# Transformer layer: attention over convolved keys, then a quantised feed-forward block

A Trainium2 kernel in raw Bass, and a series of changes to it. Each change is traced through the code, then its result is given.

The kernel runs in three stages, `project`, `attention` and `finish`, each programming the engines separately and ordering them with counting semaphores. In `attention`, 32 query blocks of 512 rows are handled in 32 steps each: four groups of four heads, times eight key tiles. The tensor engine issues `first` products `LEAD` steps ahead, from which the vector engine takes row maxima; `rows` transposes their negatives and the sync queue's `load_max` copies them into an extra row of each half of `q_s`. `score` writes a ring of three `score_ps` banks, the scalar engine exponentiates them into two `probs` buffers, and `weigh` accumulates a group's eight steps in `pv_ps`, which is copied to `o_sb` and stored. The sync queue also refills `q_s` for each block and `k_s` and `v_s` for each batch, counted by `q_loaded` and `kv_loaded`; `m_loaded` counts the `load_max` copies.

## The inputs

The reference program's inputs, by name, type and shape:

~~~text
L0_attn_x: float32 [8, 2048, 256]
L0_attn_q_w: float32 [256, 256]
L0_attn_q_b: float32 [256]
L0_attn_k_w: float32 [256, 256]
L0_attn_k_b: float32 [256]
L0_attn_v_w: float32 [256, 256]
L0_attn_v_b: float32 [256]
L0_attn_conv_w: float32 [256, 1, 3]
L0_attn_conv_b: float32 [256]
L0_attn_out_w: float32 [256, 256]
L0_attn_out_b: float32 [256]
L0_ffn_ln_gamma: float32 [256]
L0_ffn_ln_beta: float32 [256]
L0_ffn_fc1_q: int32 [256, 1024]
L0_ffn_fc1_scales: float32 [2, 1024]
L0_ffn_fc1_bias: float32 [1024]
L0_ffn_fc2_q: int32 [1024, 256]
L0_ffn_fc2_scales: float32 [8, 256]
L0_ffn_fc2_bias: float32 [256]
~~~

## The kernel

This version passes the check below. Parts that the changes do not touch are left out, as marked.

~~~python
from contextlib import ExitStack
import concourse.bass as bass
from concourse import mybir
F32 = mybir.dt.float32
F32R = mybir.dt.float32r
I32 = mybir.dt.int32
ALU = mybir.AluOpType
ACT = mybir.ActivationFunctionType
AX = mybir.AxisListType
P = 128
B, N, C = 8, 2048, 256
H, D = 16, 16
NK = N // 2
F = 1024
QB = 512
NB = B * N // QB
BPB = N // QB
CC = C // P
FC = F // P
TT = QB // P
KB = QB // 2
KT = NK // P
G = 4
HG = H // G
KROWS = 3 * D
HALF = P // 2
VC = 2 * D
DEN = NB * H // P
STEPS = G * KT
LEAD = 12
EARLY = 5
EPS = 1e-5
QB_C, KB_C, VB_C, CB_C, GA_C, BE_C, CW_C, B1_C = 0, 2, 4, 6, 8, 10, 12, 18
NCOLS = B1_C + FC
OB_R, B2_R, S1_R, S2_R = 0, C, 2 * C, 2 * C + CC * F
NROWS = S2_R + FC * C
def build_layer(nc, x, x_c, wq_t, wk_t, wv_t, wo_t, w1_q, w2_q, cols, rows, out):
    x_blk = x.rearrange("(n t p) c -> n p t c", t=TT, p=P)
    out_blk = out.rearrange("(n t p) c -> n p t c", t=TT, p=P)
    scratch = lambda name, shape: nc.dram_tensor(name, shape, F32, kind="Internal").ap()
    q_hi_d, q_lo_d = scratch("q_hi_d", [NB, C, QB]), scratch("q_lo_d", [NB, C, QB])
    k_hi_d, k_lo_d = scratch("k_hi_d", [B, C, NK]), scratch("k_lo_d", [B, C, NK])
    v_d = scratch("v_d", [B, P, G, KT * HG * D])
    x_cols = x_c.rearrange("b (c p) n -> b p c n", p=P)
    o_d = scratch("o_d", [NB, H, VC, QB])
# ... lines 46 to 48 left out
    with ExitStack() as whole:
        keep = lambda name, shape, dt=F32: whole.enter_context(nc.sbuf_tensor(name, shape, dt))
# ... lines 51 to 60 left out
        with ExitStack() as until_finish:
            room = lambda name, shape, dt=F32: until_finish.enter_context(nc.sbuf_tensor(name, shape, dt, side="right"))
# ... lines 63 to 65 left out
            q_loaded = [until_finish.enter_context(nc.semaphore(f"q_loaded{g}")) for g in range(G)]
            kv_loaded = [until_finish.enter_context(nc.semaphore(f"kv_loaded{g}")) for g in range(G)]
            w_int, w_s = room("w_int", [P, CC, F], I32), room("w_s", [P, CC, F])
            w1_f = room("w1_f", [P, CC, F])
            first_ps = [until_finish.enter_context(nc.psum_tensor(f"first_ps{i}", [P, 2, NK // 2], F32)) for i in range(2)]
            half_max = [room(f"half_max{i}", [P, 2, 2 * TT, 2]) for i in range(2)]
            first_mm, first_used = (until_finish.enter_context(nc.semaphore(n)) for n in ("first_mm", "first_used"))
            w_loaded = until_finish.enter_context(nc.semaphore("w_loaded"))
            with ExitStack() as until_attention:
                wq, wk, wv = (until_attention.enter_context(nc.sbuf_tensor(n, [P, CC, C], F32, side="right")) for n in ("wq", "wk", "wv"))
                project(nc, locals())
            two = range(2)
            mark = lambda name: whole.enter_context(nc.semaphore(name))
# ... lines 79 to 89 left out
                mark(n) for n in ("x1_up", "x1b_up", "hid_up", "ht_mm", "hhi_up", "hlo_up"))
            attention(nc, locals())
        finish(nc, locals())
def stage(nc):
    ctx = ExitStack()
    sb = lambda name, shape, dt=F32: ctx.enter_context(nc.sbuf_tensor(name, shape, dt))
    ps = lambda name, shape: ctx.enter_context(nc.psum_tensor(name, shape, F32))
    sem = lambda name: ctx.enter_context(nc.semaphore(name))
    return ctx, sb, ps, sem
def load_q(sp, e, n, g):
    for h in range(2):
        for r, src in enumerate((e["q_hi_d"], e["q_hi_d"], e["q_lo_d"])):
            heads = src[n][g * HG * D:(g + 1) * HG * D, :].rearrange("(a h d) t -> h d a t", h=2, d=D)
            at = h * HALF + r * D
            sp.dma_start(e["q_s"][g][at:at + D, :, :].bitcast(F32), heads[h]).then_inc(e["q_loaded"][g], 16)
def load_kv(sp, e, b, g):
    for h in range(2):
        for r, src in enumerate((e["k_hi_d"], e["k_lo_d"], e["k_hi_d"])):
            heads = src[b][g * HG * D:(g + 1) * HG * D, :].rearrange("(a h d) t -> h d a t", h=2, d=D)
            at = h * HALF + r * D
            sp.dma_start(e["k_s"][g][at:at + D, :, :].bitcast(F32), heads[h]).then_inc(e["kv_loaded"][g], 16)
    vs = e["v_d"][b][:, g, :].rearrange("p (a d) -> p a d", d=D)
    sp.dma_start(e["v_s"][g][:, :, :, :].rearrange("p t h c -> p (t h) c")[:, :, 0:D], vs).then_inc(e["kv_loaded"][g], 16)
def load_rows(sp, e, n, j):
    sp.dma_start(e["x_res"][j][:, :, :], e["x_blk"][n]).then_inc(e["in_loaded"][j], 16)
    for c in range(CC):
        heads = slice(c * P // D, (c + 1) * P // D)
        sp.dma_start(e["num"][j][:, c, :], e["o_d"][n][heads, 0:D, :]).then_inc(e["in_loaded"][j], 16)
def load_rden(sp, e, n, j):
    for c in range(CC):
        heads = slice(c * P // D, (c + 1) * P // D)
        each_row = e["rden_d"][n][heads, :].unsqueeze(1).to_broadcast([P // D, D, QB])
        sp.dma_start(e["rden"][j][:, c, :], each_row).then_inc(e["in_loaded"][j], 16)
def load_w1(pool, e):
    pool.dma_start(e["w_int"][:, :, :], e["w1_q"].rearrange("(a p) n -> p a n", p=P)).then_inc(e["w_loaded"], 16)
    for c in range(CC):
        scales = e["rows"][:, S1_R + c * F:S1_R + (c + 1) * F]
        pool.dma_start(e["w_s"][:, c, :], scales.to_broadcast([P, F])).then_inc(e["w_loaded"], 16)
def load_w2(pool, e):
    pool.dma_start(e["w_int"][:, :, :].rearrange("p c n -> p (c n)").rearrange("p (a n) -> p a n", n=C),
                 e["w2_q"].rearrange("(a p) n -> p a n", p=P)).then_inc(e["w_loaded"], 16)
    for c in range(CC):
        scales = e["rows"][:, S2_R + c * F:S2_R + (c + 1) * F]
        pool.dma_start(e["w_s"][:, c, :], scales.to_broadcast([P, F])).then_inc(e["w_loaded"], 16)
def project(nc, e):
# ... lines 135 to 140 left out
    with ctx:
# ... lines 142 to 168 left out
        ST = 5 * 16
        CU = 2 * CC
        block = ctx.enter_context(nc.Block())
        def each_block(eng, body):
            with eng.Fori(0, B - 1) as b:
                for j in range(BPB):
                    body(b, j)
            for j in range(BPB):
                body(B - 1, j)
        @block.sync
        def _(sp):
            def load(b, j):
                sp.dma_start(x_t[j][:, :, :], x_cols[b][:, :, j * QB:(j + 1) * QB]).then_inc(x_loaded[j], 16)
            def store(b, j):
# ... lines 183 to 185 left out
                sp.wait_ge(v_up, done)
                sp.wait_ge(begun, 1)
                by_row = lambda a: a.rearrange("(c p) n -> p c n", p=P)
                sp.dma_start(by_row(q_hi_d[m]), q_hi[i][:, :, :].bitcast(F32)).then_inc(stored[i], 16)
# ... lines 190 to 212 left out
            with sp.Fori(0, B - 1) as b:
                for j in range(BPB):
                    m = BPB * b + j
                    sp.wait_ge(q_mm, 1 + CC * m + 2 * CC)
                    sp.wait_ge(begun, 1)
                    sp.wait_ge(conv_up, 1 + CU * m + (2 * CU if j + 1 < BPB else CU))
                    sp.wait_ge(begun, 1)
                    load(b + 1, j)
                    store(b, j)
# ... lines 222 to 233 left out
            for i in two:
                sp.wait_ge(stored[i], 1 + ST * NB // 2)
        @block.tensor
        def _(pe):
            def products(b, j):
                m, i = BPB * b + j, j % 2
                pe.wait_ge(x_loaded[j], 16 * (b + 1))
                for h in range(CC):
                    pe.wait_ge(q_up, CC * m + h + 1)
                    for c in range(CC):
                        last = pe.matmul(q_ps[h][:, :], wq[:, c, h * P:(h + 1) * P], x_t[j][:, c, :],
                                         start=c == 0, stop=c == CC - 1)
                    last.then_inc(q_mm, 1)
                pe.wait_ge(conv_up, 1 + CU * m + CU)
                pe.wait_ge(k_up, 1 + CC * m)
                for h in range(CC):
                    for c in range(CC):
                        last = pe.matmul(k_ps[:, h, :], wk[:, c, h * P:(h + 1) * P], conv[i][:, c, :],
                                         start=c == 0, stop=c == CC - 1)
                last.then_inc(k_mm, 1)
                pe.wait_ge(v_up, 3 + 2 * m)
                for t in range(KB // P):
                    for c in range(CC):
                        last = pe.matmul(v_ps[:, t, :], conv[i][:, c, t * P:(t + 1) * P], wv[:, c, :],
                                         start=c == 0, stop=c == CC - 1)
                last.then_inc(v_mm, 1)
            pe.wait_ge(wqkv_loaded, 3 * 16)
            each_block(pe, products)
            def bias_rows():
                pe.wait_ge(consts, 3)
                pe.wait_ge(ob_loaded, 2 * 16)
                pe.wait_ge(vb_up, CC)
                pe.wait_ge(q_up, CC * NB + CC)
                pe.matmul(bias_ps[:, 1, :], half[:, :], row[:, B2_R:B2_R + C], start=True, stop=True).then_inc(bias_up, 1)
                for c in range(CC):
                    pe.matmul(bias_ps[:, 0, :], vb_wide[:, c, :], wo[:, c, :], start=c == 0, stop=False)
                pe.matmul(bias_ps[:, 0, :], ones[0:1, :], row[:, OB_R:OB_R + C], start=False, stop=True).then_inc(bias_up, 1)
            pe.wait_ge(q_loaded[0], 6 * 16)
            pe.wait_ge(kv_loaded[0], 7 * 16)
            for part in range(EARLY):
                t, a = part // 2, part % 2
                for keys in two:
                    if part > 0:
                        pe.wait_ge(first_used, 2 * (part - 1) + keys + 1)
                    for h in two:
                        at = slice(h * HALF, h * HALF + KROWS)
                        last = pe.matmul(first_ps[keys][:, h, :], q_s[0][at, a, t * P:(t + 1) * P],
                                         k_s[0][at, a, keys * 512:(keys + 1) * 512], start=True, stop=True)
                    last.then_inc(first_mm, 1)
                if part == 0:
                    bias_rows()
            pe.sem_inc(first_used, 2)
        @block.scalar
        def _(act):
            def products_out(b, j):
                m, i = BPB * b + j, j % 2
                act.wait_ge(lo_up, 1 + 2 * m)
                for h in range(CC):
                    act.wait_ge(q_mm, 1 + CC * m + h + 1 + CC)
                    nc.scalar.activation(q_f[i][:, h, :], q_ps[h][:, :], ACT.Identity,
                                         bias=qb_scaled[:, h:h + 1], scale=float(D) ** -0.5).then_inc(q_up, 1)
                act.wait_ge(k_mm, m + 1)
                for h in range(CC):
                    nc.scalar.activation(k_f[i][:, h, :], k_ps[:, h, :], ACT.Identity,
                                         bias=col[:, KB_C + h:KB_C + h + 1]).then_inc(k_up, 1)
                act.wait_ge(stored[i], 1 + BPB * ST // 2 * b + ST * (j // 2))
                act.wait_ge(v_mm, 1 + m + 2)
                nc.scalar.activation(v_f[i][:, :, :, :].rearrange("p g t x -> p t g x"),
                                     v_ps[:, :, :].rearrange("p t (g x) -> p t g x", g=G), ACT.Copy).then_inc(v_up, 2)
            act.sem_inc(q_up, CC)
            act.wait_ge(qb_up, 1)
            each_block(act, products_out)
        @block.vector
        def _(dve):
# ... lines 308 to 330 left out
            def upper_halves(b, j):
                m, i = BPB * b + j, j % 2
                dve.wait_ge(stored[i], 1 + BPB * ST // 2 * b + ST * (j // 2))
                dve.wait_ge(q_up, CC * m + 2 * CC)
                dve.tensor_copy(q_hi[i][:, :, :], q_f[i][:, :, :]).then_inc(hi_up, 1)
                dve.wait_ge(k_up, 1 + CC * m + CC)
                dve.tensor_copy(k_hi[i][:, :, :], k_f[i][:, :, :]).then_inc(hi_up, 1)
            for g in range(G):
                dve.memset(v_s[g][:, :, :, :], 1.0).then_inc(ones_up, 1)
            dve.wait_ge(col_loaded, 16)
            dve.tensor_scalar(qb_scaled[:, :], col[:, QB_C:QB_C + CC], float(D) ** -0.5, None, ALU.mult).then_inc(qb_up, 1)
            dve.wait_ge(consts, 3)
            for c in range(CC):
# ... lines 344 to 354 left out
            for part in range(EARLY):
                t, a = part // 2, part % 2
                for keys in two:
                    dve.wait_ge(first_mm, 2 * part + keys + 1)
                    dve.reduce_max(half_max[0][:, :, a * TT + t, keys], first_ps[keys][:, :, :], AX.X).then_inc(first_used, 1)
            dve.wait_ge(bias_up, 2)
# ... lines 361 to 386 left out
def attention(nc, e):
# ... lines 388 to 399 left out
    with ctx:
        two, groups = range(2), range(G)
        RING = 3
        probs = [sb(f"probs{i}", [P, HG, QB]) for i in two]
        SQ = 32
# ... lines 405 to 408 left out
        score_ps = [ps(f"score_ps{i}", [P, QB]) for i in range(RING)]
        pv_ps = ps("pv_ps", [P, QB])
        m_loaded = [sem(f"m_loaded{g}") for g in groups]
        o_stored = [sem(f"o_stored{i}") for i in two]
        maxed, blank, row_up = (sem(n) for n in ("maxed", "neg_max_blank", "row_up"))
        scored, exped, pv_done, o_up = (sem(n) for n in ("scored", "exped", "pv_done", "o_up"))
        den_loaded, rden_up, rden_stored = sem("early_den_loaded"), sem("early_rden_up"), sem("early_rden_stored")
        begun = sem("sp_begun2")
        w_up, w_used, b1_mm, b1_up = sem("w_up"), sem("w_used"), sem("b1_mm"), sem("b1_up")
        QL, KVL, ML, OS = 6 * 16, 7 * 16, 2 * (P // SQ) * 16, 16
        half_rows = range(2)
        LD = (1 + 2 * CC) * 16
        ROWS_AT = STEPS - 7
        warm = sb("warm", [P, 1])
        FIRSTS = 2 * STEPS * NB
        TURN = (2 * KT - LEAD) % KT
        SKIP = 1
        def bank(s, u):
            return score_ps[(4 * s + u) % RING]
        assert (4 * STEPS + SKIP) % RING == 0
        block = ctx.enter_context(nc.Block())
        @block.sync
        def _(sp):
            def load_max(n, g):
                sp.wait_ge(row_up, 1 + G * n + g + 1)
                sp.wait_ge(begun, 1)
                for h in half_rows:
                    at = h * HALF + KROWS
                    row = q_s[g][at:at + 1, :, :].rearrange("p a (t q) -> p (a t) q", t=TT)
                    for k in range(P // SQ):
                        square = max_row[g % 2][k * SQ + h * 2 * TT:k * SQ + (h + 1) * 2 * TT, :]
                        sp.dma_start(row[:, :, k * SQ:(k + 1) * SQ].bitcast(F32), square).then_inc(m_loaded[g], 16)
            def one_block(n, refill, next_kv):
                for g in groups:
                    if g + 1 < G:
                        load_max(n, g + 1)
                    elif refill:
                        load_max(n + 1, 0)
                    if refill:
                        if next_kv is None:
                            sp.wait_ge(scored, 4 * (STEPS * n + KT * (g + 1)))
                        else:
                            sp.wait_ge(pv_done, STEPS * n + KT * (g + 1) + 2)
                            sp.wait_ge(begun, 1)
                            load_kv(sp, e, next_kv, g)
                            sp.wait_ge(kv_loaded[g], KVL * (next_kv + 1))
                        sp.wait_ge(begun, 1)
                        load_q(sp, e, n + 1, g)
                    if not refill and g == G - 2:
                        sp.wait_ge(rden_up, 1)
                        sp.dma_start(all_rdens[0], dens[0][:, :]).then_inc(rden_stored, 16)
                        sp.wait_ge(rden_stored, 16)
                        for i in two:
                            load_rden(sp, e, i, i)
                    sp.wait_ge(o_up, 1 + G * n + g + 1)
                    sp.wait_ge(begun, 1)
                    heads = o_d[n][g * HG:(g + 1) * HG, :, :].rearrange("h c t -> (h c) t")
                    sp.dma_start(heads, o_sb[g % 2][:, :]).then_inc(o_stored[g % 2], 16)
            sp.sem_inc(begun, 1)
            for given in (*o_stored, *m_loaded, o_up, row_up, ht_mm, hlo_up, r1_up, x1b_up, hid_up):
                sp.sem_inc(given, 1)
            load_max(0, 0)
            for g in groups[2:]:
                load_kv(sp, e, 0, g)
                load_q(sp, e, 0, g)
            with sp.Fori(0, B - 1) as b:
                for j in range(BPB):
                    one_block(BPB * b + j, True, b + 1 if j == BPB - 1 else None)
            for j in range(BPB - 1):
                one_block(BPB * (B - 1) + j, True, None)
            for i in two:
                sp.wait_ge(o_stored[i], 1 + OS * (DEN - 1) * P // H * G // 2)
            for k in range(DEN - 1):
                sp.dma_start(dens[k][:, :], all_dens[k]).then_inc(den_loaded, 16)
            for i in two:
                load_rows(sp, e, i, i)
            one_block(NB - 1, False, None)
            sp.wait_ge(rden_up, DEN - 1)
            for k in range(1, DEN - 1):
                sp.dma_start(all_rdens[k], dens[k][:, :]).then_inc(rden_stored, 16)
            sp.wait_ge(rden_stored, 16 * (DEN - 1))
            for i in two:
                sp.wait_ge(o_stored[i], 1 + OS * NB * G // 2)
        @block.tensor
        def _(pe):
            def first(n, part, u):
                g, r = part // KT % G, part % KT
                n1 = n + part // STEPS
                keys, h = u // 2, u % 2
                if r == 0 and u == 0:
                    pe.wait_ge(q_loaded[g], QL * (n1 + 1))
                    if isinstance(n1, int) and n1 == 0:
                        pe.wait_ge(kv_loaded[g], KVL)
                t, a = r // 2, r % 2
                if h == 0:
                    pe.wait_ge(first_used, 2 * (STEPS * n + part) + keys + 1)
                at = slice(h * HALF, h * HALF + KROWS)
                done = pe.matmul(first_ps[keys][:, h, :], q_s[g][at, a, t * P:(t + 1) * P],
                                 k_s[g][at, a, keys * 512:(keys + 1) * 512], start=True, stop=True)
                if h == 1:
                    done.then_inc(first_mm, 1)
            def score(n, s, u, more):
                n, s = (n + 1, 0) if s == STEPS else (n, s)
                g, t, a, h = s // KT, s % KT, u // 2, u % 2
                if t == 0 and u == 0:
                    pe.wait_ge(m_loaded[g], 1 + ML * (n + 1))
                skipped = SKIP if s == 0 and u < RING - SKIP else 0
                pe.wait_ge(exped, 4 * (STEPS * n + s) + u + 1 + skipped)
                at = slice(h * HALF, h * HALF + KROWS + 1)
                pe.matmul(bank(s, u)[:, :], k_s[g][at, a, t * P:(t + 1) * P],
                          q_s[g][at, a, :], start=True, stop=True).then_inc(scored, 1)
            def weigh(n, s):
                g, t = s // KT, s % KT
                if t == 0:
                    pe.wait_ge(o_up, 1 + G * n + g)
                pe.wait_ge(exped, 4 * (STEPS * n + s + 1) + RING)
                for h in range(HG):
                    last = pe.matmul(pv_ps[h * VC:(h + 1) * VC, :], v_s[g][:, t, h, :], probs[s % 2][:, h, :],
                                     start=t == 0, stop=t == KT - 1)
                last.then_inc(pv_done, 1)
            def again(s, keys):
                if s == STEPS - LEAD and keys == 0:
                    pe.wait_ge(first_used, FIRSTS + 2)
                for h in range(2):
                    at = slice(h * HALF, h * HALF + KROWS)
                    pe.matmul(first_ps[1][:, h, :], q_s[G - 1][at, 0, 0:P], k_s[G - 1][at, 0, keys * 512:(keys + 1) * 512],
                              start=True, stop=True)
            def first_rows(t):
                if t == 0:
                    pe.wait_ge(attn_up, 1)
                    pe.wait_ge(first_used, FIRSTS + 1)
                for c in range(CC):
                    last = pe.matmul(first_ps[0][:, t // 2, t % 2 * C:(t % 2 + 1) * C], num[0][:, c, t * P:(t + 1) * P],
                                     wo[:, c, :], start=c == 0, stop=c == CC - 1)
                if t % 2:
                    last.then_inc(proj_mm, 1)
            def hidden_bias():
                pe.wait_ge(w_used, 1)
                pe.wait_ge(first_used, FIRSTS + 2)
                for f in range(FC):
                    for c in range(CC):
                        last = pe.matmul(first_ps[1][:, 0, f:f + 1], w1_f[:, c, f * P:(f + 1) * P],
                                         col[:, BE_C + c:BE_C + c + 1], start=c == 0, stop=c == CC - 1)
                last.then_inc(b1_mm, 1)
            def first_hidden():
                pe.wait_ge(b1_up, 1)
                pe.wait_ge(hid_up, 1 + TT)
                for c in range(CC):
                    for t in range(TT):
                        last = pe.transpose(first_ps[1][:, c, t * P:(t + 1) * P], hid[:, t, c * P:(c + 1) * P], ident[:, :])
                    last.then_inc(ht_mm, 1)
            def one_block(n, more):
                for s in range(STEPS):
                    ahead = more or s + LEAD < STEPS
                    follow = more or s + 1 < STEPS
                    if follow:
                        score(n, s + 1, 0, more)
                        score(n, s + 1, 1, more)
                    if ahead:
                        first(n, s + LEAD, 0)
                        first(n, s + LEAD, 1)
                    else:
                        again(s, 0)
                    if follow:
                        score(n, s + 1, 2, more)
                    if ahead:
                        first(n, s + LEAD, 2)
                        first(n, s + LEAD, 3)
                    else:
                        again(s, 1)
                    if follow:
                        score(n, s + 1, 3, more)
                    weigh(n, s)
                    if not more and ROWS_AT <= s < ROWS_AT + TT:
                        first_rows(s - ROWS_AT)
            pe.sem_inc(exped, RING)
            for part in range(EARLY, LEAD):
                for u in range(4):
                    first(0, part, u)
            for u in range(4):
                score(0, 0, u, True)
            with pe.Fori(0, NB - 1) as n:
                one_block(n, True)
            one_block(NB - 1, False)
            hidden_bias()
            first_hidden()
        @block.scalar
        def _(act):
            def exps(n, s):
                n, s = (n + 1, 0) if s == STEPS else (n, s)
                k = STEPS * n + s
                act.wait_ge(pv_done, k + 1)
                for u in range(HG):
                    act.wait_ge(scored, 4 * k + u + 1)
                    nc.scalar.activation(probs[s % 2][:, u, :], bank(s, u)[:, :], ACT.Exp).then_inc(exped, 1)
            def one_block(n, more):
                for s in range(STEPS):
                    if more or s + 1 < STEPS:
                        exps(n, s + 1)
                    if s % KT == KT - 1:
                        g = s // KT
                        act.wait_ge(o_stored[g % 2], 1 + OS * 2 * n + OS * (g // 2))
                        act.wait_ge(pv_done, STEPS * n + s + 1 + 2)
                        nc.scalar.activation(o_sb[g % 2][:, :], pv_ps[:, :], ACT.Copy).then_inc(o_up, 1)
            act.sem_inc(pv_done, 2)
            exps(0, 0)
            with act.Fori(0, NB - 1) as n:
                one_block(n, True)
            one_block(NB - 1, False)
            act.wait_ge(shifted[1], 1)
            for t in range(TT):
                nc.scalar.activation(hid[:, t, :], x1[:, t, :], ACT.Identity, bias=shift[1][:, t:t + 1],
                                     scale=rstd[1][:, t:t + 1]).then_inc(hid_up, 1)
            for c in range(CC):
                act.wait_ge(ht_mm, 1 + c + 1)
                nc.scalar.activation(h_hi[:, c, :], first_ps[1][:, c, :], ACT.Copy).then_inc(hhi_up, 1)
            nc.scalar.activation(warm[:, :], ident[:, 0:1], ACT.Silu)
        @block.vector
        def _(dve):
            def maxima(n, part):
                g, r = part // KT % G, part % KT
                t, a = r // 2, r % 2
                for keys in half_rows:
                    dve.wait_ge(first_mm, 2 * (STEPS * n + part) + keys + 1)
                    dve.reduce_max(half_max[g % 2][:, :, a * TT + t, keys], first_ps[keys][:, :, :], AX.X)\
                        .then_inc(first_used, 1)
                if r == KT - 1:
                    dve.wait_ge(first_used, 2 * (STEPS * n + part + 1) + 2)
                    halves = half_max[g % 2][:, :, :, :].rearrange("p h c k -> p (h c) k")
                    dve.tensor_reduce(neg_max[g % 2][:, 0:TT * HG], halves, AX.X, ALU.max, negate=True)\
                        .then_inc(maxed, 1)
            def rows(n, s):
                g = (s - TURN) // KT + 1
                n, g = (n + 1, 0) if g == G else (n, g)
                slot, full = (g - 2, n + 1) if g >= 2 else (g + 2, n)
                dve.wait_ge(m_loaded[slot], 1 + ML * full)
                dve.wait_ge(maxed, G * n + g + 1)
                dve.transpose(max_row[g % 2][:, :], neg_max[g % 2][:, :].bitcast(F32)).then_inc(row_up, 1)
            def first_statistics(k, src):
                for t in range(TT):
                    dve.bn_stats(stats[k][:, t, :], src[:, t, :]).then_inc(st[k], 1)
                dve.drain()
                for t in range(TT):
                    dve.bn_aggr(mv[k][:, t, :], stats[k][:, t, :]).then_inc(st[k], 1)
                dve.wait_ge(st[k], 2 * TT)
                dve.tensor_scalar(var_e[k][:, :], mv[k][:, :, 1], EPS, None, ALU.add).then_inc(st[k], 1)
            def one_block(n, more):
                for s in range(STEPS):
                    if more or s + LEAD < STEPS:
                        maxima(n, s + LEAD)
                    if s % KT == TURN and (more or s + KT < STEPS):
                        rows(n, s)
            for i in two:
                dve.memset(neg_max[i][:, :].bitcast(F32), 0.0).then_inc(blank, 1)
            dve.wait_ge(blank, 2)
            for part in range(EARLY, LEAD):
                maxima(0, part)
                if part - LEAD == TURN - KT:
                    rows(0, part - LEAD)
            with dve.Fori(0, NB - 1) as n:
                one_block(n, True)
            one_block(NB - 1, False)
            dve.wait_ge(den_loaded, 16 * (DEN - 1))
            for k in range(DEN - 1):
                dve.reciprocal(dens[k][:, :], dens[k][:, :]).then_inc(rden_up, 1)
            dve.wait_ge(xob_up, 1)
            for a in two:
                dve.wait_ge(proj_mm, a + 1)
                dve.tensor_tensor(r1[:, 2 * a:2 * a + 2, :], first_ps[0][:, a, :].rearrange("p (t c) -> p t c", c=C),
                                  x_res[0][:, 2 * a:2 * a + 2, :], ALU.add).then_inc(r1_up, 1)
            dve.wait_ge(r1_up, 1 + 2)
            first_statistics(0, r1)
            dve.wait_ge(pw[0], 1)
            for t in range(TT):
                dve.tensor_scalar(x1[:, t, :], r1[:, t, :], mv[0][:, t, 0:1], rstd[0][:, t:t + 1],
# ... lines 684 to 696 left out
        def _(pool):
            pool.wait_ge(scored, 4 * STEPS)
            load_w1(pool, e)
            pool.wait_ge(w_loaded, 3 * 16)
# ... lines 701 to 717 left out
            FH = FC // CC
# ... lines 719 to 744 left out
def finish(nc, e):
# ... lines 746 to 755 left out
    with ctx:
        two = range(2)
        RING = FC
        UNROLL = 4
# ... lines 760 to 776 left out
        LD = (1 + 2 * CC) * 16
        SN = 2 * TT + 1
        LAST = NB + 1
        TURNS = (NB - 4) // UNROLL
        block = ctx.enter_context(nc.Block())
        class Round:
            def __init__(self, i, k):
                self.i, self.k, self.n = i, k, UNROLL * i + 2 + k
            def has(self, d):
                return not isinstance(self.i, int) or 0 <= self.n + d < NB
            def buf(self, d, count=2):
                return (2 + self.k + d) % count
            def pair(self, d):
                return 2 * self.i + (2 + self.k + d) // 2
        def rounds(eng, body, behind_two=lambda: None):
            for n in range(2):
                body(Round(0, n - 2))
            behind_two()
            with eng.Fori(0, TURNS) as i:
                for k in range(UNROLL):
                    body(Round(i, k))
            for n in range(2 + UNROLL * TURNS, LAST + 1):
                body(Round(TURNS, n - 2 - UNROLL * TURNS))
        @block.sync
        def _(sp):
            def body(r):
                n = r.n
                if r.has(0) and r.has(2):
                    sp.wait_ge(r1_up, 2 * n + 3)
                    sp.wait_ge(sp_begun, 1)
                    load_rows(sp, e, n + 2, r.buf(2))
                    load_rden(sp, e, n + 2, r.buf(2))
                if r.has(-2):
                    sp.wait_ge(y_up, 1 + TT * n - TT)
                    sp.wait_ge(sp_begun, 1)
                    sp.dma_start(out_blk[n - 2], y_out[r.buf(-2)][:, :, :]).then_inc(out_stored[r.buf(-2)], 16)
# ... lines 813 to 816 left out
            def last_rden():
                sp.wait_ge(rden_up, 1)
                sp.dma_start(all_rdens[DEN - 1], dens[:, :]).then_inc(rden_stored, 16)
                sp.wait_ge(rden_stored, 16)
            rounds(sp, body, last_rden)
            for j in two:
                sp.wait_ge(out_stored[j], 1 + 16 * NB // 2)
        @block.tensor
        def _(pe):
            def project_out(n, j):
                pe.wait_ge(attn_up, n + 1)
                pe.wait_ge(r1_up, 1 + 2 * n)
                for t in range(TT):
                    for c in range(CC):
                        last = pe.matmul(proj_ps[t // 2][:, t % 2, :], num[j][:, c, t * P:(t + 1) * P], wo[:, c, :],
                                         start=c == 0, stop=c == CC - 1)
                    if t % 2:
                        last.then_inc(proj_mm, 1)
            def turn_hidden(n):
                pe.wait_ge(hid_up, 1 + TT * n + TT)
                pe.wait_ge(hlo_up, 1 + CC * n)
                for c in range(CC):
                    for t in range(TT):
                        last = pe.transpose(ht_ps[c][:, t * P:(t + 1) * P], hid[:, t, c * P:(c + 1) * P], ident[:, :])
                    last.then_inc(ht_mm, 1)
            def fc1(n, f):
                if f == 0:
                    pe.wait_ge(hlo_up, 1 + CC * n + CC)
                pe.wait_ge(act_up, FC * n + f + 1)
                cut = slice(f * P, (f + 1) * P)
                pairs = [(w, h, c) for c in range(CC) for w, h in ((w1_hi, h_hi), (w1_lo, h_hi), (w1_hi, h_lo))]
                for i, (w, h, c) in enumerate(pairs):
                    last = pe.matmul(fc1_ps[f % 2][:, :], w[:, c, cut], h[:, c, :], start=i == 0,
                                     stop=i == len(pairs) - 1)
                last.then_inc(fc1_mm, 1)
            def fc2(n, j, part):
                if part == 0:
                    pe.wait_ge(alo_up, FC * n + FC + RING)
                    pe.wait_ge(r3_up, 1 + 2 * n)
                t, half = part // 2, part % 2
                cut = slice(t * P, (t + 1) * P)
                for f in range(half * FC // 2, (half + 1) * FC // 2):
                    for i, (a, w) in enumerate(((a_hi, w2_hi), (a_hi, w2_lo), (a_lo, w2_hi))):
                        last = pe.matmul(fc2_ps[t // 2][:, t % 2, :], a[j][:, f, cut], w[:, f, :],
                                         start=f == 0 and i == 0, stop=f == FC - 1 and i == 2)
                if part % 4 == 3:
                    last.then_inc(fc2_mm, 1)
            def body(r):
                n = r.n
                for f in range(FC):
                    if r.has(0):
                        fc1(n, f)
                    if f == 0 and r.has(1):
                        project_out(n + 1, r.buf(1))
                    if f == FC - 1 and r.has(1):
                        turn_hidden(n + 1)
                    if r.has(-1):
                        for part in {FC - 2: (), FC - 1: (FC - 2, FC - 1)}.get(f, (f,)):
                            fc2(n - 1, r.buf(-1), part)
# ... lines 876 to 878 left out
        @block.scalar
        def _(act):
            def hidden_hi(n):
                act.wait_ge(fc1_mm, 1 + FC * n)
                for c in range(CC):
                    act.wait_ge(ht_mm, 1 + CC * n + c + 1)
                    nc.scalar.activation(h_hi[:, c, :], ht_ps[c][:, :], ACT.Copy).then_inc(hhi_up, 1)
            def silu(n, f):
                act.wait_ge(alo_up, FC * n + f + 1)
                act.wait_ge(fc1_mm, 1 + FC * n + f + 1)
                nc.scalar.activation(act_f[f % RING][:, :], fc1_ps[f % 2][:, :], ACT.Silu,
                                     bias=b1[:, f:f + 1]).then_inc(act_up, 1)
            def normalise(n, k, src, dst, up):
                act.wait_ge(shifted[k], n + 1)
                for t in range(TT):
                    nc.scalar.activation(dst[:, t, :], src[:, t, :], ACT.Identity, bias=shift[k][:, t:t + 1],
                                         scale=rstd[k][:, t:t + 1]).then_inc(up, 1)
            def body(r):
                n = r.n
                for f in range(FC):
                    if r.has(0):
                        silu(n, f)
                    if f == 2 and r.has(-2):
                        act.wait_ge(out_stored[r.buf(-2)], 1 + 16 * r.pair(-2))
                        normalise(n - 2, 2, r3, y_out[r.buf(-2)], y_up)
                    if f == 4 and r.has(1):
                        act.wait_ge(ht_mm, 1 + CC * n + CC)
                        normalise(n + 1, 1, x1, hid, hid_up)
                if r.has(1):
# ... lines 908 to 912 left out
        def _(dve):
            def statistics(n, k, src):
                for t in range(TT):
                    dve.bn_stats(stats[k][:, t, :], src[:, t, :]).then_inc(st[k], 1)
                dve.drain()
                for t in range(TT):
                    dve.bn_aggr(mv[k][:, t, :], stats[k][:, t, :]).then_inc(st[k], 1)
                dve.wait_ge(st[k], SN * n + 2 * TT)
                dve.tensor_scalar(var_e[k][:, :], mv[k][:, :, 1], EPS, None, ALU.add).then_inc(st[k], 1)
            def mean_shift(n, k):
                dve.wait_ge(pw[k], n + 1)
                dve.scalar_tensor_tensor(out=shift[k][:, :], in0=mv[k][:, :, 0], scalar=-1.0, in1=rstd[k][:, :],
                                         op0=ALU.mult, op1=ALU.mult).then_inc(shifted[k], 1)
            def normalise_1(n):
                dve.wait_ge(pw[0], n + 1)
                dve.wait_ge(hid_up, 1 + TT * n)
                for t in range(TT):
                    dve.tensor_scalar(x1[:, t, :], r1[:, t, :], mv[0][:, t, 0:1], rstd[0][:, t:t + 1],
                                      ALU.subtract, ALU.mult).then_inc(x1_up, 1)
            def residual_1(n, j):
                dve.wait_ge(xob_up, n + 1)
                for a in two:
                    dve.wait_ge(proj_mm, 2 * n + a + 1)
                    dve.tensor_tensor(r1[:, 2 * a:2 * a + 2, :], proj_ps[a][:, :, :], x_in[j][:, 2 * a:2 * a + 2, :],
                                      ALU.add).then_inc(r1_up, 1)
            def residual_3(n, slot):
                dve.wait_ge(x1b_up, 1 + n + 1)
                dve.wait_ge(y_up, 1 + TT * n)
                for a in two:
                    dve.wait_ge(fc2_mm, 2 * n + a + 1 + 3)
                    dve.tensor_tensor(r3[:, 2 * a:2 * a + 2, :], fc2_ps[a][:, :, :],
                                      x1_b2[slot][:, 2 * a:2 * a + 2, :], ALU.add).then_inc(r3_up, 1)
            def hidden_lo(n):
                for c in range(CC):
                    dve.wait_ge(hhi_up, CC * n + c + 1)
                    dve.tensor_tensor(h_lo[:, c, :], ht_ps[c][:, :], h_hi[:, c, :].bitcast(F32), ALU.subtract)\
                        .then_inc(hlo_up, 1)
            def upper(n, j, f):
                if f == 0:
                    dve.wait_ge(fc2_mm, 2 * n + 1)
                dve.wait_ge(act_up, FC * n + f + 3)
                dve.tensor_copy(a_hi[j][:, f, :], act_f[f % RING][:, :]).then_inc(ahi_up, 1)
            def body(r):
                n = r.n
# ... lines 957 to 988 left out
            def last_rden():
                dve.wait_ge(den_loaded, 16)
                dve.reciprocal(dens[:, :], dens[:, :]).then_inc(rden_up, 1)
# ... lines 992 to 994 left out
            def root(n, k):
                pool.wait_ge(st[k], SN * (n + 1))
                pool.tensor_tensor(rstd[k][:, :], var_e[k][:, :], minus_half[:, :], ALU.pow).then_inc(pw[k], 1)
            def lower(n, j, f):
                pool.wait_ge(ahi_up, FC * n + f + 1)
                pool.tensor_tensor(a_lo[j][:, f, :], act_f[f % RING][:, :], a_hi[j][:, f, :].bitcast(F32), ALU.subtract)\
                    .then_inc(alo_up, 1)
# ... lines 1002 to 1029 left out
def kernel(L0_attn_x, L0_attn_q_w, L0_attn_q_b, L0_attn_k_w, L0_attn_k_b, L0_attn_v_w, L0_attn_v_b, L0_attn_conv_w,
# ... lines 1031 to 1035 left out
    def by_channel(v):
        return np.asarray(v).reshape(-1, P).T
# ... lines 1038 to 1053 left out
    args = {k: nc.dram_tensor(k + "_in", v.shape, mybir.dt.from_np(v.dtype), kind="ExternalInput").ap()
            for k, v in arrays.items()}
    out = nc.dram_tensor("y_out_d", (B * N, C), F32, kind="ExternalOutput").ap()
# ... lines 1057 to 1060 left out
~~~

## The check

Each version is built for the chip and then run in the instruction-level simulator with its race detector on. The run must end, and the outputs must be finite and agree with the reference within bounds. A version can fail by a data race (a PSUM bank conflict among them), a semaphore race, a deadlock, NaN or inf, wrong values, a read of memory that it has not written, or a refusal by the build. The simulator fills memory that was never written with NaN and refuses most reads of bytes that still belong to an earlier tile.

## Change 1, to the kernel above

~~~diff
--- before.py
+++ after.py
@@ -507,8 +507,8 @@
                                  k_s[g][at, a, keys * 512:(keys + 1) * 512], start=True, stop=True)
                 if h == 1:
                     done.then_inc(first_mm, 1)
-            def score(n, s, u, more):
-                n, s = (n + 1, 0) if s == STEPS else (n, s)
+            def score(n, s, u):
+                n, s = (n + 1, s - STEPS) if s >= STEPS else (n, s)
                 g, t, a, h = s // KT, s % KT, u // 2, u % 2
                 if t == 0 and u == 0:
                     pe.wait_ge(m_loaded[g], 1 + ML * (n + 1))
@@ -517,15 +517,18 @@
                 at = slice(h * HALF, h * HALF + KROWS + 1)
                 pe.matmul(bank(s, u)[:, :], k_s[g][at, a, t * P:(t + 1) * P],
                           q_s[g][at, a, :], start=True, stop=True).then_inc(scored, 1)
-            def weigh(n, s):
+            def weigh(n, s, part):
                 g, t = s // KT, s % KT
-                if t == 0:
-                    pe.wait_ge(o_up, 1 + G * n + g)
-                pe.wait_ge(exped, 4 * (STEPS * n + s + 1) + RING)
+                if part == 0:
+                    if t == 0:
+                        pe.wait_ge(o_up, 1 + G * n + g)
+                    pe.wait_ge(exped, 4 * (STEPS * n + s + 1) + RING)
+                queries = slice(part * QB // 2, (part + 1) * QB // 2)
                 for h in range(HG):
-                    last = pe.matmul(pv_ps[h * VC:(h + 1) * VC, :], v_s[g][:, t, h, :], probs[s % 2][:, h, :],
-                                     start=t == 0, stop=t == KT - 1)
-                last.then_inc(pv_done, 1)
+                    last = pe.matmul(pv_ps[h * VC:(h + 1) * VC, queries], v_s[g][:, t, h, :], probs[s % 2][:, h, queries],
+                                     start=t == 0 and part == 0, stop=t == KT - 1, skip_group_check=True)
+                if part == 1:
+                    last.then_inc(pv_done, 1)
             def again(s, keys):
                 if s == STEPS - LEAD and keys == 0:
                     pe.wait_ge(first_used, FIRSTS + 2)
@@ -562,31 +565,33 @@
                     ahead = more or s + LEAD < STEPS
                     follow = more or s + 1 < STEPS
                     if follow:
-                        score(n, s + 1, 0, more)
-                        score(n, s + 1, 1, more)
+                        score(n, s + 1, 1)
                     if ahead:
                         first(n, s + LEAD, 0)
                         first(n, s + LEAD, 1)
                     else:
                         again(s, 0)
                     if follow:
-                        score(n, s + 1, 2, more)
+                        score(n, s + 1, 2)
+                    weigh(n, s, 0)
+                    if follow:
+                        score(n, s + 1, 3)
                     if ahead:
                         first(n, s + LEAD, 2)
                         first(n, s + LEAD, 3)
                     else:
                         again(s, 1)
-                    if follow:
-                        score(n, s + 1, 3, more)
-                    weigh(n, s)
+                    if more or s + 2 < STEPS:
+                        score(n, s + 2, 0)
+                    weigh(n, s, 1)
                     if not more and ROWS_AT <= s < ROWS_AT + TT:
                         first_rows(s - ROWS_AT)
             pe.sem_inc(exped, RING)
             for part in range(EARLY, LEAD):
                 for u in range(4):
                     first(0, part, u)
-            for u in range(4):
-                score(0, 0, u, True)
+            for k in range(HG + 1):
+                score(0, k // HG, k % HG)
             with pe.Fori(0, NB - 1) as n:
                 one_block(n, True)
             one_block(NB - 1, False)
~~~

The change issues each step's first score one step early, splits weigh into two halves of the query columns interleaved with score and first, and sets start only in the first half. Two things are to be checked: whether part 1 at t == 0 overwrites stale sums in pv_ps in every head's quadrant, and whether score(n, s + 2, 0) waits on exped and m_loaded for nothing that weigh(n, s, 1) must release.

`pv_ps` is `[P, QB]` in fp32, 2048 bytes a partition and so one bank, and head h writes `h * VC:(h + 1) * VC`, one 32-partition quadrant. At t == 0, part 0 gives each of the four heads `start`. The Trainium skill's page "PSUM — Partial Sum Buffer" states that this clears the written-bits of the whole bank in that quadrant, and that a later matmul without it overwrites where the bit is clear. So part 1 overwrites columns 256 to 511 at t == 0 and adds for t = 1 to 7.

With k = 32n + s, `score(n, s + 2, 0)` waits for `exped` at 4(k + 2) + 1, one more at a block's start. Three are given, so it needs two or three exps of step k + 1. Those wait for `pv_done` at k + 2, two given: weighs through k − 1, plus scores already issued.

`m_loaded` for group g + 1 is waited for at s = 8g + 6. Its `rows` runs at 8g + 4, and its `load_max` follows an `o_up` wait for group g − 1, weighed by step 8g − 1.

Verdict: it passes the check.

Result: the version passed the check.

## Change 2, on top of change 1

~~~diff
--- before.py
+++ after.py
@@ -27,7 +27,7 @@
 VC = 2 * D
 DEN = NB * H // P
 STEPS = G * KT
-LEAD = 12
+LEAD = 14
 EARLY = 5
 EPS = 1e-5
 QB_C, KB_C, VB_C, CB_C, GA_C, BE_C, CW_C, B1_C = 0, 2, 4, 6, 8, 10, 12, 18
@@ -421,7 +421,7 @@
         ROWS_AT = STEPS - 7
         warm = sb("warm", [P, 1])
         FIRSTS = 2 * STEPS * NB
-        TURN = (2 * KT - LEAD) % KT
+        TURN = (2 * KT - 1 - LEAD) % KT
         SKIP = 1
         def bank(s, u):
             return score_ps[(4 * s + u) % RING]
~~~

The change raises LEAD from 12 to 14 and lowers by one the expression that gives TURN, moving the step at which rows runs. Two things are to be checked: whether every rows call follows, in the vector engine's order, the maxima call that completes its group's neg_max, and whether first, two steps further ahead, reads q_s and k_s only after the loads for that block and group have landed.

`TURN` becomes (16 − 1 − 14) % 8 = 1, so `rows` runs at s = 1, 9, 17 and 25 for groups 1, 2, 3 and the next block's 0. In those steps `maxima(n, s + LEAD)` takes parts 15, 23, 31 and 39, each with r == 7, and stands ahead of `rows`, which also waits on `maxed`. Before the loop, part 7 satisfies `part - LEAD == TURN - KT` and calls `rows(0, -7)` for group 0. In the last block part 31 still runs at s = 17, so the order holds there too.

In the block loop `first` enters a group at s = 2, 10, 18 and 26 and waits for `q_loaded[g]` at 96(n1 + 1); one `load_q` per block adds 6 × 16 = 96. With new keys, the sync queue waits for `kv_loaded[g]` before `load_q`. For block 0's groups 2 and 3, `load_kv` is merely queued ahead, but all these copies have 16 or 128 outer rows and use 16 engines. The Trainium skill's page "DMA: Bandwidth & Descriptors" states that an engine's semaphore increment lands after all its earlier writes, so a full `q_loaded` covers the keys.

Verdict: it passes the check.

Result: the version passed the check.

## Change 3, on top of change 1

~~~diff
--- before.py
+++ after.py
@@ -27,7 +27,7 @@
 VC = 2 * D
 DEN = NB * H // P
 STEPS = G * KT
-LEAD = 12
+LEAD = 14
 EARLY = 5
 EPS = 1e-5
 QB_C, KB_C, VB_C, CB_C, GA_C, BE_C, CW_C, B1_C = 0, 2, 4, 6, 8, 10, 12, 18
@@ -464,6 +464,14 @@
                     sp.wait_ge(begun, 1)
                     heads = o_d[n][g * HG:(g + 1) * HG, :, :].rearrange("h c t -> (h c) t")
                     sp.dma_start(heads, o_sb[g % 2][:, :]).then_inc(o_stored[g % 2], 16)
+                    if g + 2 < G:
+                        load_max(n, g + 2)
+                    elif refill:
+                        load_max(n + 1, g + 2 - G)
+                    if refill and next_kv is not None:
+                        sp.wait_ge(kv_loaded[g], KVL * (next_kv + 1))
+                        sp.wait_ge(begun, 1)
+                        load_q(sp, e, n + 1, g)
             sp.sem_inc(begun, 1)
             for given in (*o_stored, *m_loaded, o_up, row_up, ht_mm, hlo_up, r1_up, x1b_up, hid_up):
                 sp.sem_inc(given, 1)
@@ -471,6 +479,7 @@
             for g in groups[2:]:
                 load_kv(sp, e, 0, g)
                 load_q(sp, e, 0, g)
+            load_max(0, 1)
             with sp.Fori(0, B - 1) as b:
                 for j in range(BPB):
                     one_block(BPB * b + j, True, b + 1 if j == BPB - 1 else None)
@@ -592,9 +601,8 @@
                     first(0, part, u)
             for k in range(HG + 1):
                 score(0, k // HG, k % HG)
-            with pe.Fori(0, NB - 1) as n:
-                one_block(n, True)
-            one_block(NB - 1, False)
+            for n in range(NB):
+                one_block(n, n < NB - 1)
             hidden_bias()
             first_hidden()
         @block.scalar
@@ -610,11 +618,6 @@
                 for s in range(STEPS):
                     if more or s + 1 < STEPS:
                         exps(n, s + 1)
-                    if s % KT == KT - 1:
-                        g = s // KT
-                        act.wait_ge(o_stored[g % 2], 1 + OS * 2 * n + OS * (g // 2))
-                        act.wait_ge(pv_done, STEPS * n + s + 1 + 2)
-                        nc.scalar.activation(o_sb[g % 2][:, :], pv_ps[:, :], ACT.Copy).then_inc(o_up, 1)
             act.sem_inc(pv_done, 2)
             exps(0, 0)
             with act.Fori(0, NB - 1) as n:
@@ -649,6 +652,10 @@
                 dve.wait_ge(m_loaded[slot], 1 + ML * full)
                 dve.wait_ge(maxed, G * n + g + 1)
                 dve.transpose(max_row[g % 2][:, :], neg_max[g % 2][:, :].bitcast(F32)).then_inc(row_up, 1)
+            def sums(n, g):
+                dve.wait_ge(o_stored[g % 2], 1 + OS * 2 * n + OS * (g // 2))
+                dve.wait_ge(pv_done, STEPS * n + KT * (g + 1) + 2)
+                dve.tensor_copy(o_sb[g % 2][:, :], pv_ps[:, :]).then_inc(o_up, 1)
             def first_statistics(k, src):
                 for t in range(TT):
                     dve.bn_stats(stats[k][:, t, :], src[:, t, :]).then_inc(st[k], 1)
@@ -663,6 +670,8 @@
                         maxima(n, s + LEAD)
                     if s % KT == TURN and (more or s + KT < STEPS):
                         rows(n, s)
+                    if s % KT == KT - 1 and (more or s < STEPS - 1):
+                        sums(n, s // KT)
             for i in two:
                 dve.memset(neg_max[i][:, :].bitcast(F32), 0.0).then_inc(blank, 1)
             dve.wait_ge(blank, 2)
@@ -676,6 +685,7 @@
             dve.wait_ge(den_loaded, 16 * (DEN - 1))
             for k in range(DEN - 1):
                 dve.reciprocal(dens[k][:, :], dens[k][:, :]).then_inc(rden_up, 1)
+            sums(NB - 1, G - 1)
             dve.wait_ge(xob_up, 1)
             for a in two:
                 dve.wait_ge(proj_mm, a + 1)
~~~

The change sets LEAD to 14, adds load_max and load_q calls on the sync queue, unrolls the tensor engine's block loop, and moves the pv_ps copy into o_sb to the vector engine as sums. Two things are to be checked: whether m_loaded and q_loaded rise per block by exactly what score, rows and first count, and whether sums can wait on pv_done and o_stored without a cycle.

`load_max` issues 2 × 4 copies of 16 increments, which is `ML` = 128, and `score` waits for `m_loaded[g]` at 1 + 128(n + 1). Ahead of its loop the sync queue now calls `load_max(0, 1)`. Block 0 with g = 0 still opens with `load_max(n, g + 1)`, which is `load_max(0, 1)` again. Both wait for `row_up` at 3 and `begun` at 1, so the second passes at once.

Its first copy writes the same bytes of row `KROWS` in `q_s[1]`, and no line between waits on `m_loaded[1]`. The Trainium skill's page "DMA: Bandwidth & Descriptors" states that a shared queue does not order two writes; the completion semaphore is the ordering that a kernel author has. The writes race. A chip is harmed too: `m_loaded[1]` reaches 257 in block 0, the count that block 1's `score` awaits.

The added `load_q` doubles `q_loaded` in the same way, but first in block 3, where `next_kv` is given. `sums` closes no circle: where a step still has `maxima(n, s + LEAD)`, that precedes it, so `first` and then `weigh` proceed, and `o_stored` concerns group g − 2.

Verdict: it fails with a data race.

Result: the version failed with a data race.

~~~text
RaceCondition: Single-core race (core 0)
WRITE(q_s1) without proper synchronization with prior op WRITE(q_s1) that updates m_loaded1 to 17, but this WRITE only waited on m_loaded1 >= 0. Both are SDMA packets (numbered per (queue, engine) ring, over the whole run, in the order their producers registered them): prior is packets on HWDGE queue of SP (qSPDynamicHW) engines 0,1,2,3,4,5,6,7 (#258 on engine 0); current is packets on HWDGE queue of SP (qSPDynamicHW) engines 0,1,2,3,4,5,6,7 (#266 on engine 0): same ring (engine 0), but no packet from #258 up to (not including) #266 carries DMB or WB, and a bit on the later packet itself order [cut]
[cut]
~~~

## Change 4, to the kernel above

~~~diff
--- before.py
+++ after.py
@@ -464,6 +464,14 @@
                     sp.wait_ge(begun, 1)
                     heads = o_d[n][g * HG:(g + 1) * HG, :, :].rearrange("h c t -> (h c) t")
                     sp.dma_start(heads, o_sb[g % 2][:, :]).then_inc(o_stored[g % 2], 16)
+                    if g + 2 < G:
+                        load_max(n, g + 2)
+                    elif refill:
+                        load_max(n + 1, g + 2 - G)
+                    if refill and next_kv is not None:
+                        sp.wait_ge(kv_loaded[g], KVL * (next_kv + 1))
+                        sp.wait_ge(begun, 1)
+                        load_q(sp, e, n + 1, g)
             sp.sem_inc(begun, 1)
             for given in (*o_stored, *m_loaded, o_up, row_up, ht_mm, hlo_up, r1_up, x1b_up, hid_up):
                 sp.sem_inc(given, 1)
~~~

The change adds, after each o_sb store in the sync engine's one_block, a load_max for the group two ahead and, when next_kv is given, a kv_loaded wait and a load_q. Two things are to be checked: whether m_loaded[g] rises per block by exactly the ML that score and rows count, and whether each added load_q finishes writing q_s[g] before first and score read block n + 1 there.

In block 0 the sync queue stores `o_sb` for g = 0, and the added line then calls `load_max(n, g + 2)`, which is `load_max(0, 2)`. The next trip, g = 1, opens with the old `load_max(n, g + 1)`, which is `load_max(0, 2)` again. Each call adds 2 × 4 × 16 = 128, so `m_loaded[2]` goes from 1 to 257, where `score` and `rows` count 129.

Both calls wait for `row_up` at 4 and `begun` at 1, so the second passes at once. Its copies write the same bytes of rows `KROWS` and `HALF + KROWS` in `q_s[2]` with no wait on `m_loaded[2]` between, and copies on one queue can finish their writes out of order. The two writes race. On a chip, block 1's `score`, waiting for 257, is released by block 0's copies and can read the old row.

The added `load_q` is a second fault: with `next_kv` given, that trip has already called `load_q(n + 1, g)`, so `q_loaded[g]` rises by 192 and `first` can read `q_s[g]` during the repeat. That needs j == 3, block 3, so the `load_max` pair is met first.

Verdict: it fails with a data race.

Result: the version failed with a data race.

~~~text
RaceCondition: Single-core race (core 0)
WRITE(q_s2) without proper synchronization with prior op WRITE(q_s2) that updates m_loaded2 to 17, but this WRITE only waited on m_loaded2 >= 1. Both are SDMA packets (numbered per (queue, engine) ring, over the whole run, in the order their producers registered them): prior is packets on HWDGE queue of SP (qSPDynamicHW) engines 0,1,2,3,4,5,6,7 (#273 on engine 0); current is packets on HWDGE queue of SP (qSPDynamicHW) engines 0,1,2,3,4,5,6,7 (#281 on engine 0): same ring (engine 0), but no packet from #273 up to (not including) #281 carries DMB or WB, and a bit on the later packet itself order [cut]
[cut]
~~~
